# A change to a kernel

A Trainium2 kernel in raw Bass. Each change is traced through the code before it is run; then its result is given, and at the end why.

## The inputs

From the reference program:

~~~python
kernel_name = 'mk_perceiver_d1_seqx_r8_d5b9d4'
~~~

The reference program's inputs, by name, type and shape:

~~~text
x: float32 [16, 64, 256]
ctx_2048: float32 [16, 1601, 256]
L0_xattn_ln_w: float32 [256]
L0_xattn_ln_b: float32 [256]
L0_xattn_wq: float32 [2048, 256]
L0_xattn_wq_scale: float32 []
L0_xattn_q_in_scale: float32 [256]
L0_xattn_wqx: float32 [2048, 256]
L0_xattn_wqx_scale: float32 []
L0_xattn_qx_in_scale: float32 [256]
L0_xattn_wk: float32 [1024, 256]
L0_xattn_wk_scale: float32 []
L0_xattn_k_in_scale: float32 [256]
L0_xattn_wv: float32 [1024, 256]
L0_xattn_wv_scale: float32 []
L0_xattn_v_in_scale: float32 [256]
L0_xattn_w_kv_x: float32 [2048, 256]
L0_xattn_qln_w: float32 [128]
L0_xattn_qln_b: float32 [128]
L0_xattn_kln_w: float32 [128]
L0_xattn_kln_b: float32 [128]
L0_xattn_qxln_w: float32 [128]
L0_xattn_qxln_b: float32 [128]
L0_xattn_kxln_w: float32 [128]
L0_xattn_kxln_b: float32 [128]
L0_xattn_wproj: float32 [256, 4096]
L0_xattn_proj_w_scale: float32 []
L0_xattn_proj_in_scale: float32 []
L0_xattn_proj_smooth: float32 [4096]
L0_attn_attn_norm_w: float32 [256]
L0_attn_ffn_norm_w: float32 [256]
L0_attn_qkv_w: float32 [768, 256]
L0_attn_o_w: float32 [256, 256]
L0_attn_ffn_up_w: float32 [1024, 256]
L0_attn_ffn_down_w: float32 [256, 512]
L0_ffn_gate_w: float32 [704, 256]
L0_ffn_up_w: float32 [704, 256]
L0_ffn_down_w: float32 [256, 704]
L0_ffn_gate_s: float32 [704]
L0_ffn_up_s: float32 [704]
L0_ffn_down_s: float32 [256]
~~~

## The kernel

This version passes the check below. Parts that the changes do not touch are left out, as marked.

~~~python
from contextlib import ExitStack
import numpy as np
import concourse.bass as bass
from concourse import mybir
ALU = mybir.AluOpType
ACT = mybir.ActivationFunctionType
F32 = mybir.dt.float32
F16 = mybir.dt.float16
BF16 = mybir.dt.bfloat16
I32 = mybir.dt.int32
U16 = mybir.dt.uint16
X = mybir.AxisListType.X
P = 128
B, S, C = 16, 64, 256
KC = C // P
G, HPG, D = 8, 2, 128
NH = G * HPG
BT = P // S
TILES = B // BT
T = B * S
L = 1601
CH = -(-L // P)
LP = CH * P
# ... lines 24 to 27 left out
INT_ROUND = 1.5 * 2.0 ** 23
# ... lines 29 to 31 left out
class Chain:
    def __init__(self, eng, sem, total, turn, base=0):
        self.eng, self.sem, self.total, self.turn, self.base, self.n = eng, sem, total, turn, base, 0
    def done(self, ins):
        ins.then_inc(self.sem, 1)
        self.n += 1
        self.eng.wait_ge(self.sem, self.turn * self.total + self.base + self.n)
# ... lines 39 to 43 left out
def rsqrt(eng, chain, out, v, tmp):
    chain.done(eng.tensor_scalar(out.bitcast(I32), v.bitcast(I32), -0.5, RSQRT_SEED, ALU.mult, ALU.add))
    for _ in range(3):
        chain.done(eng.tensor_tensor(tmp, out, out, ALU.mult))
        chain.done(eng.scalar_tensor_tensor(tmp, tmp, -0.5, v, ALU.mult, ALU.mult))
        chain.done(eng.scalar_tensor_tensor(out, tmp, 1.5, out, ALU.add, ALU.mult))
RSQRT_OPS = 10
def products(pe, out, lhs, rhs, start, stop, parts=((0, 0), (0, 1), (1, 0))):
    for n, (i, j) in enumerate(parts):
        last = pe.matmul(out, lhs[i], rhs[j], start=start and n == 0, stop=stop and n == len(parts) - 1)
    return last
EXACT_LEFT = ((0, 0), (0, 1))
def attend_self_and_cross(nc, a, scr_q, scr_core, scr_x):
    with ExitStack() as cross_sems, ExitStack() as self_sems, ExitStack() as ctx:
        ident = ctx.enter_context(nc.sbuf_tensor("a_ident", [P, P], F32))
        early = ExitStack()
        def sb(name, shape, dt=F32):
            return early.enter_context(nc.sbuf_tensor("a_" + name, shape, dt))
        def sem(name):
            used.append(self_sems.enter_context(nc.semaphore("a_" + name)))
            return used[-1]
        used = []
        NW = [NH * D, NH * D, G * D, G * D]
# ... lines 67 to 70 left out
        wst_own = sb("wst", [P, 2, KC, 1024])
# ... lines 72 to 86 left out
        wst = [wst_own[:, 0], wst_own[:, 1], qT[:], qxf[:].rearrange("p u n -> p (u n)").rearrange("p (k n) -> p k n", k=KC)]
# ... lines 88 to 94 left out
        hv = sb("hv", [P, 8])
        rin = sb("rin", [P, 2, 4])
        wsc = sb("wsc", [P, 6])
        smooth = sb("smooth", [P, 2 * NH])
# ... lines 99 to 110 left out
        wst_ready = [sem(f"wst_ready{n}") for n in range(4)]
        ident_ready = sem("ident_ready")
# ... lines 113 to 124 left out
        whi_ready = sem("whi_ready")
        wlo_ready = sem("wlo_ready")
# ... lines 127 to 207 left out
        def unit_dst(u):
            _, _, h, kind = unit_heads(u)
# ... lines 210 to 228 left out
        SPT = 8
        SPB = SPT // BT
        STEPS = SPB * B
        KU = 7
        REM = L - 1536
        A_CH = 4
        TPB = 3
        late = ctx.enter_context(ExitStack())
        def xsb(name, shape, dt=F32):
            return late.enter_context(nc.sbuf_tensor("x_" + name, shape, dt))
        def xsem(name):
            return cross_sems.enter_context(nc.semaphore("x_" + name))
        stage = xsb("stage", [P, 2, 7 * C])
        ctxT = [xsb("ctxT0", [P, 2, KC, LP], F16)]
        sq = xsb("sq", [P, 2, 512])
        xhv = xsb("hv", [P, 8])
        xsmooth = xsb("smooth", [P, 2 * NH])
        wm = xsb("wm", [P, G])
        ss = xsb("ss", [P, 2 * CH])
        rk = xsb("rk", [P, 2 * CH])
        tk = xsb("tk", [P, 2 * CH])
        m1 = xsb("m1", [P, 2])
        m2 = xsb("m2", [P, 2])
        negm = xsb("negm", [P, 2])
        ls = xsb("ls", [P, 2, 2])
        rl = xsb("rl", [P, 2])
        xsb("gap0", [P, (32768 - 27648 - 4096 - 576) // 4])
        kraw = xsb("kraw", [P, 2 * CH, D])
        kn = xsb("kn", [P, 2 * CH, D])
        ctxp = [xsb("ctxp0", [P, 2, CH, C], F16)]
        kf = xsb("kf", [P, 4, 512])
        on = xsb("on", [P, 2, C])
        onT = xsb("onT", [P, 2, C], F16)
        srem = xsb("srem", [P, 2, REM])
        xsb("gap1", [P, (86016 - 32768 - 3 * 13312 - 8192 - 2048 - 1024 - 520) // 4])
        xkT = [xsb("kT0", [P, 2, 2, LP], F16)]
        ctxT.append(xsb("ctxT1", [P, 2, KC, LP], F16))
        ctxp.append(xsb("ctxp1", [P, 2, CH, C], F16))
        xkT.append(xsb("kT1", [P, 2, 2, LP], F16))
        wv = xsb("wv", [P, 2, KC, G * D], F16)
        qs = xsb("qs", [P, BT, 2, NH * S], F16)
        pb = xsb("pb", [P, 2, LP])
        xpt = xsb("pt", [P, 2, 2, LP], F16)
        xy = xsb("y", [P, NH * S])
        xys = xsb("ys", [P, 2, NH * S], BF16)
        wvst = [xy[:], xys[:].rearrange("p b n -> p (b n)").bitcast(F32)]
        xyb = xsb("yb", [P, NH * S], BF16)
        xeb = xsb("eb", [P, NH * S], U16)
        xyf = xsb("yf", [P, NH * S], BF16)
        catx = xsb("catx", [P, NH, P], F16)
# ... lines 279 to 284 stand in the diff
        ox = late.enter_context(nc.psum_tensor("x_ox", [P, 512], F32))
        ready = xsem("ready")
        wkst_ready = [xsem(f"wst_ready{n}") for n in range(2)]
# ... lines 288 to 298 left out
        ctx_ready = xsem("ctx_ready")
        ctxT_ready = xsem("ctxT_ready")
        kc_filled = xsem("kc_filled")
# ... lines 302 to 319 left out
        pv_done = xsem("pv_done")
# ... lines 321 to 325 left out
        xo_filled = xsem("xo_filled")
        xy_ready = xsem("y_ready")
# ... lines 328 to 333 stand in the diff
            return isinstance(t, int) and t == TILES - 1
        ORDER = [("m", 0), ("sr", 0), ("sc", 0), ("oa", -2), ("pv", -1, 0), ("tr", 0), ("tr", 1), ("pv", -1, 1),
# ... lines 336 to 351 left out
        K_ORDER = [o[1] for o in ORDER if o[0] == "m"]
# ... lines 353 to 378 left out
        def wait_tp(pe, t, j, o):
# ... lines 380 to 388 left out
            pe.wait_ge(kf_ready, KU)
        def chunks(i):
            return range(2 * i, min(2 * i + 2, CH))
        def pieces(rows, half, slot):
# ... lines 393 to 397 left out
            else:
                for i in range(4):
                    lo, hi = L * i // 4, L * (i + 1) // 4
# ... lines 401 to 408 left out
        def _(sp):
            sp.dma_start(xs[:], a["x"].rearrange("(t p) c -> p t c", p=P)).then_inc(in_ready, 16)
            sp.dma_start(vec[:], a["vec"]).then_inc(vec_ready, 16)
            sp.dma_start(hv[:], a["head_vec"]).then_inc(vec_ready, 16)
            sp.dma_start(wsc[:], a["scales"].partition_broadcast(P)).then_inc(vec_ready, 16)
            sp.dma_start(smooth[:], a["smooth"]).then_inc(vec_ready, 16)
            n = 0
            for m, name in enumerate(["wqxT", "wqT", "wkT", "wvT"]):
                for c in range(NW[m] // 1024):
                    if n >= 4:
                        sp.wait_ge(wlo_ready, n - 3)
                    sp.dma_start(wst[n % 4], a[name].rearrange("(k p) n -> p k n", p=P)[:, :, c * 1024:(c + 1) * 1024]
                                 ).then_inc(wst_ready[n % 4], 16)
# ... lines 422 to 433 left out
            def load_rows(b, half):
                dst = stage[:, half, 0:(7 if half == 0 else 5) * C].rearrange("p (c n) -> p c n", n=C)
                src = a["ctx"][bass.ds(b, 1)].rearrange("o l n -> (o l) n")
                lo, hi = (0, 7) if half == 0 else (7, 12)
                sp.dma_start(dst, src[lo * P:hi * P, :].rearrange("(c p) n -> p c n", p=P)).then_inc(stage_ready[half], 16)
                if half:
                    sp.dma_start(stage[0:L - 12 * P, 1, 5 * C:6 * C], src[12 * P:L, :]).then_inc(stage_ready[half], 16)
            def load_features(b, half):
                src = a["ctxT"][bass.ds(b, 1)].rearrange("o c l -> (o c) l")
                sp.dma_start(stage[:, half, 0:L], src[half * P:(half + 1) * P, :]).then_inc(stage_ready[half], 16)
# ... lines 444 to 447 left out
            sp.wait_ge(wlo_ready, 4)
# ... lines 449 to 453 left out
            sp.dma_start(xhv[:], a["head_vec"]).then_inc(ready, 16)
            sp.dma_start(xsmooth[:], a["smooth"]).then_inc(ready, 16)
# ... lines 456 to 468 left out
            for half in range(2):
                sp.wait_ge(ctx_ready, 4 * half + 4)
# ... lines 471 to 478 left out
            def steps(t):
                for j in range(SPT):
                    jj, b = j % SPB, t * BT + j // SPB
                    if jj < 2 and not (is_last(t) and j >= SPB):
                        sp.wait_ge(ctxT_ready, (b + 1) * 8 + 4 * jj + 4)
                        load_rows(b + 1, jj)
                    if jj >= 2 and not is_last(t):
                        sp.wait_ge(ctx_ready, (b + 1) * 8 + 4 * (jj - 2) + 4)
# ... lines 487 to 492 left out
                        store(t - 1)
# ... lines 494 to 499 stand in the diff
                             ).then_inc(xstored, 16)
            steps(0)
            for t in range(1, TILES - 1):
                steps(t)
# ... lines 504 to 509 stand in the diff
        def _(gp):
            gp.memset(ident[:], 0.0).then_inc(ident_ready, 1)
            gp.wait_ge(ident_ready, 1)
            gp.affine_select(out=ident[:], in_=ident[:], compare_op=ALU.not_equal, fill=1.0, base=0,
                             pattern=[[-1, P]], channel_multiplier=1).then_inc(ident_ready, 1)
            gp.memset(pp[:], 0.0).then_inc(ident_ready, 1)
            def split_queries(T):
                for i in range(4):
# ... lines 518 to 521 left out
                    hi, lo = (qxT[:, part, :, 4 * i * S:(4 * i + 4) * S].rearrange("p b (h s) -> p h b s", s=S)
                              for part in range(2))
                    gp.tensor_scalar(hi, src, 1.0, 0.0, ALU.mult, ALU.add).then_inc(pool, 1)
                    gp.wait_ge(pool, T * 4 + i + 1)
                    gp.tensor_tensor(lo, src, hi, ALU.subtract).then_inc(qx_parts, 1)
# ... lines 527 to 531 left out
            def low_weights(n):
                for k in range(KC):
                    gp.wait_ge(wide_ready, KC * (n - 4) + k + 1)
                    gp.tensor_tensor(weights(1, k, n * 1024, (n + 1) * 1024), wst[n % 4][:, k],
                                     weights(0, k, n * 1024, (n + 1) * 1024), ALU.subtract).then_inc(wvk_ready, 1)
# ... lines 537 to 547 left out
            def convert(rows, half, b, slot, loads, n):
# ... lines 549 to 552 left out
                gp.tensor_scalar(hi, src, 1.0, 0.0, ALU.mult, ALU.add).then_inc(ctx_hi, 1)
                return hi, lo, src
            def convert_piece(rows, half, b, slot, loads, n, hi_count):
                hi, lo, src = convert(rows, half, b, slot, loads, n)
                gp.wait_ge(ctx_hi, hi_count)
                gp.tensor_tensor(lo, src, hi, ALU.subtract).then_inc(ctx_ready if rows else ctxT_ready, 1)
            def split_unit(JK, j, i):
                cs = chunks(i)
                n = len(cs) * P
                gp.wait_ge(kf_ready, JK * KU + i + 1)
# ... lines 563 to 567 left out
                gp.tensor_scalar(dst[0], src, 1.0, 0.0, ALU.mult, ALU.add).then_inc(khi_ready, 1)
                gp.wait_ge(khi_ready, JK * KU + i + 1)
                gp.tensor_tensor(dst[1], src, dst[0], ALU.subtract).then_inc(kT_ready, 1)
            def low_keys(n):
                gp.wait_ge(wk_wide, n + 1)
                gp.tensor_tensor(wk[:, 1, n], wkst[n], wk[:, 0, n], ALU.subtract).then_inc(wk_ready, 1)
            def clear_pads(slot, rows):
                for p in range(2):
                    if rows:
                        gp.memset(ctxp[slot][64:P, p, CH - 1, :], 0.0).then_inc(pads_ready, 1)
                    else:
                        gp.memset(ctxT[slot][:, p, :, L:LP], 0.0).then_inc(pads_ready, 1)
# ... lines 580 to 615 left out
            for A_ in range(2):
                gp.memset(pb[:, A_, L:LP], 0.0).then_inc(pads_ready, 1)
# ... lines 618 to 626 left out
            def first_step(j, between, behind):
                for kind, n in POOL_ORDER:
                    if kind == "k":
                        split_unit(j + 1, j + 1, n)
                    else:
# ... lines 632 to 637 stand in the diff
                        first_step(j, (second_features, second_rows)[j], (second_features, second_rows)[j])
                        continue
                    JK = t * SPT + j + 1
                    jj, b = j % SPB, t * BT + j // SPB
                    rows = jj < 2
                    convert_here = (rows and not (is_last(t) and j >= SPB)) or (not rows and not is_last(t))
                    half = jj % 2
                    slot = (j // SPB + 1) % 2 if rows else (j // SPB) % 2
                    for kind, n in POOL_ORDER:
                        if kind == "k" and has(t, j, ("tr", n)):
                            split_unit(JK, j + 1, n)
                        if kind == "c" and convert_here:
                            if n == 0 and not (is_first(t) and j < 2):
                                if rows:
                                    gp.wait_ge(pv_done, b * 8)
                            if n == 0 and not rows:
                                gp.wait_ge(kc_filled, (b + 1) * SPB * KU)
                            per_b = 3 if half else 2
# ... lines 656 to 661 stand in the diff
            steps(TILES - 1)
        @block.scalar
        def _(act):
            act.wait_ge(vec_ready, 16 * 4)
            def high_weights(n, ks=range(KC)):
                m = [0, 0, 1, 1, 2, 3][n]
                act.wait_ge(wst_ready[n % 4], 16 * (n // 4 + 1))
                for k in ks:
                    act.activation(weights(0, k, n * 1024, (n + 1) * 1024), wst[n % 4][:, k], ACT.Copy,
                                   scale=vec[:, k, 2 + m:3 + m]).then_inc(whi_ready, 1)
                    if n >= 4:
                        act.activation(wst[n % 4][:, k], wst[n % 4][:, k], ACT.Copy, scale=vec[:, k, 2 + m:3 + m]
# ... lines 674 to 696 left out
            def head(t, u):
# ... lines 698 to 702 left out
                act.activation(unit_dst(u), tr[:, bank].rearrange("p (h b s) -> p h b s", h=4, b=BT), ACT.Identity,
                               scale=hv[:, col:col + 1], bias=hv[:, 4 + col:5 + col]).then_inc(turned, 1)
# ... lines 705 to 708 left out
            def high_probs(t, j):
                wait_filled(act, t, ("p", j))
                act.activation(pt[:, 4 * j:4 * j + 4, :].rearrange("p u n -> p (u n)"), tr[:, bank_of(("p", j))],
                               ACT.Copy).then_inc(pt_ready, 1)
# ... lines 713 to 747 left out
            def parts_of_weights(n):
                act.wait_ge(setup, n + 1)
                act.activation(wk[:, 0, n], wkst[n], ACT.Copy, scale=WSCALE)
                act.activation(wkst[n], wkst[n], ACT.Copy, scale=WSCALE).then_inc(wk_wide, 1)
            def high_outputs():
                act.wait_ge(core_ready, TILES)
                act.wait_ge(wv_loaded, 32)
                for n in range(2):
                    act.activation(wv[:, 0, n], wvst[n], ACT.Copy, scale=WSCALE).then_inc(wvhi_ready, 1)
            def raw_keys(t, JK, jk, i):
                at = K_ORDER.index(i)
                u = JK * KU + at
                n = len(chunks(i)) * 2 * P
                act.wait_ge(kc_filled, u + 1)
# ... lines 762 to 768 left out
                act.activation(sq[:, (jk * KU + at) % 2, 0:n], src, ACT.Square).then_inc(sq_ready, 1)
            def keep_k(JK, jk, i, bank):
# ... lines 771 to 775 left out
                act.activation(kf[:, (jk * KU + i) % 4, 0:n], tp[:, bank, 0:n], ACT.Identity, scale=xhv[:, 3:4],
                               bias=xhv[:, 7:8]).then_inc(kf_ready, 1)
            def work(t, j, o):
# ... lines 779 to 786 left out
                elif kind == "sr":
                    act.wait_ge(sr_filled, J * 2 + o[1] + 1)
                    act.activation(srem[:, o[1]], tp[:, tp_bank(j, o), 0:REM], ACT.Copy).then_inc(sr_ready, 1)
# ... lines 790 to 851 left out
        def _(pe):
# ... lines 853 to 859 left out
            def project(T, bank):
                m = min(bank // 4, 2) if bank < HU else 3
                if isinstance(T, int) and T == 0:
                    pe.wait_ge(xq_ready, KC * (m + 1))
                    if bank < 8:
                        pe.wait_ge(wlo_ready, bank // 2 + 1)
                    else:
                        pe.wait_ge(wvk_ready, KC)
                wait_proj_bank(pe, T, bank)
                for k in range(KC):
                    last = products(pe, pr[:, proj_bank(T, bank)], [rounded(m)[:, k, T * P:(T + 1) * P]],
                                    [weights(i, k, bank * 512, (bank + 1) * 512) for i in range(2)],
                                    k == 0, k == KC - 1, EXACT_LEFT)
                last.then_inc(proj_done, 1)
            def fill(t, u):
# ... lines 875 to 908 left out
            def project_k(JK, jk, i):
                at = K_ORDER.index(i)
# ... lines 911 to 1037 left out
        def _(v):
# ... lines 1039 to 1065 left out
            def quantise(c, at, n, kept=None):
                at = slice(at, at + n)
# ... lines 1068 to 1136 left out
            def square_sum(JK, jk, i):
                n = len(chunks(i)) * 2
                at = K_ORDER.index(i)
# ... lines 1140 to 1158 left out
            def normalise_keys(JK, half):
# ... lines 1160 to 1163 left out
                lo, hi = (0, 2 * A_CH) if half == 0 else (2 * A_CH, 2 * CH)
# ... lines 1165 to 1167 left out
            def work(t, j, o):
# ... lines 1169 to 1187 left out
                elif kind == "pt":
# ... lines 1189 to 1191 left out
                    v.tensor_tensor(xpt[:, A_, 1, i * 512:i * 512 + n], tp[:, tp_bank(j, o), 0:n],
                                    xpt[:, A_, 0, i * 512:i * 512 + n], ALU.subtract).then_inc(ptlo_ready, 1)
                elif kind == "on":
# ... lines 1195 to 1198 left out
                    v.wait_ge(pv_done, J * 2 + o[1] + 1)
                    v.tensor_scalar(on[:, A_], ox[:, 0:C], rl[:, A_:A_ + 1], None, ALU.mult).then_inc(on_ready, 1)
                elif kind == "oa":
                    v.wait_ge(onThi_ready, J * 2 + o[1] + 1)
                    v.tensor_tensor(onT[:, 1], tp[:, tp_bank(j, o), 0:C], onT[:, 0], ALU.subtract).then_inc(onT_ready, 1)
# ... lines 1204 to 1214 left out
            def quantise_out(t, J, j, n):
# ... lines 1216 to 1218 left out
                else:
                    v.wait_ge(q_chain, SETUP_Q + (t * BT + j // SPB - 1) * QUANT + n)
# ... lines 1221 to 1228 left out
                else:
# ... lines 1230 to 1233 left out
                    v.tensor_tensor(catx[:].rearrange("p h (b s) -> p b h s", b=BT)[:, slot],
                                    xy[:].rearrange("p (h s) -> p h s", s=S), xyf[:].rearrange("p (h s) -> p h s", s=S),
                                    ALU.subtract).then_inc(cat_ready, 1)
                    return
                ins.then_inc(q_chain, 1)
            def attend(t, c):
                for j in range(2):
# ... lines 1241 to 1243 left out
                    v.tensor_tensor(sm[:, 8 * j:8 * j + 8, :], src, mx[:, 8 * j:8 * j + 8].unsqueeze(2).to_broadcast([P, 8, S]),
                                    ALU.subtract).then_inc(sub_ready, 1)
# ... lines 1246 to 1310 left out
            v.tensor_tensor(mg[:], yf[:], yb[:], ALU.add).then_inc(core_rounded, 1)
# ... lines 1312 to 1324 left out
            steps(TILES - 1)
            for o in (("oa", -2), ("ob", -2), ("on", -1), ("oa", -1), ("ob", -1)):
                work(TILES - 1, SPT, o)
            for n in range(5):
                quantise_out(TILES - 1, STEPS + 1, SPT + 1, n)
def finish(nc, a, scr_core, scr_x, out):
    HD = C // NH
    NB = 8
    BL = S // NB
    INTER = 512
    FF = 704
# ... lines 1336 to 1340 left out
    HQ = NH // QH
# ... lines 1342 to 1347 left out
    with ExitStack() as ctx:
        def sb(name, shape, dt=F32):
# ... lines 1350 to 1358 stand in the diff
        prod = area[:, 5120:5120 + PAIRS * W]
        ob = area[:, 7424:7936].rearrange("p (t n) -> p t n", t=BL)
        flow = sb("flow", [P, 4352])
        tern_raw = flow[:, 0:3072]
# ... lines 1363 to 1365 left out
        tern = sb("tern", [P, 3072], F16)
        wup = sb("wup", [P, KC, 2 * INTER])
# ... lines 1368 to 1372 left out
        gate_up_s = back[:, 0:2 * FF]
# ... lines 1374 to 1380 stand in the diff
        pscale = sb("pscale", [P, 1])
        wabs = sb("wabs", [P, 3])
        wmean = sb("wmean", [P, 3])
        winv = sb("winv", [P, 3])
        cat = sb("cat", [P, NCAT, 2 * NH, P], F16)
        xr = sb("xr", [P, TILES, C])
        yy = sb("yy", [P, TILES, C])
# ... lines 1388 to 1394 stand in the diff
        b16 = sb("b16", [P, 2, C], F16)
        u16 = sb("u16", [P, 2, INTER], F16)
        aT = sb("aT", [P, 2 * C], F16)
        bT = sb("bT", [P, 2 * C], F16)
        uT = sb("uT", [P, 2 * INTER], F16)
        nT = sb("nT", [P, 2 * C])
        fT = sb("fT", [P, 2 * C])
        qkv = [sb(f"qkv{n}", [P, 2, 3 * C]) for n in range(2)]
# ... lines 1403 to 1414 left out
        ps = ctx.enter_context(nc.psum_tensor("f_ps", [P, 8, 512], F32))
# ... lines 1416 to 1419 left out
        tw_ready = sem("tw_ready")
# ... lines 1421 to 1435 stand in the diff
        act_chain = sem("act_chain")
# ... lines 1437 to 1455 left out
        QKV, OW, DW = 0, KC * 3 * C, KC * 3 * C + KC * C
        TERN = [(QKV, KC * 3 * C, 3 * C * C), (OW, KC * C, C * C), (DW, 4 * C, C * INTER)]
# ... lines 1458 to 1466 stand in the diff
                for half, scr in enumerate((scr_core, scr_x)):
                    sp.dma_start(cat[:, t % NCAT, half * NH:(half + 1) * NH, :].rearrange("p h n -> p (h n)"), scr[t]
# ... lines 1469 to 1490 left out
                sp.dma_start(cx[u % 2], scr_ctx[u].rearrange("(l p) n -> p l n", p=P)).then_inc(cx_in[u % 2], 16)
# ... lines 1492 to 1503 stand in the diff
                         ).then_inc(tw_ready, 16)
# ... lines 1505 to 1510 stand in the diff
            sp.dma_start(rope[:], a["rope"]).then_inc(vec_ready, 16)
# ... lines 1512 to 1532 left out
            for n in range(2):
                sp.wait_ge(stored[n], UNITS // 2 * 16)
        @block.gpsimd
        def _(gp):
            gp.memset(ident[:], 0.0).then_inc(ident_ready, 1)
            gp.wait_ge(ident_ready, 1)
            gp.affine_select(out=ident[:], in_=ident[:], compare_op=ALU.not_equal, fill=1.0, base=0,
                             pattern=[[-1, P]], channel_multiplier=1).then_inc(ident_ready, 1)
            gp.wait_ge(ident_ready, 2)
# ... lines 1542 to 1555 stand in the diff
                gp.tensor_tensor(wgu[:, k], wgu[:, k], gate_up_s, ALU.mult).then_inc(folded, 1)
            gp.tensor_tensor(wdn[:, 0:FC - 1], wdn[:, 0:FC - 1], down_s.unsqueeze(1).to_broadcast([P, FC - 1, C]), ALU.mult
                             ).then_inc(folded, 1)
            w = FF - (FC - 1) * P
# ... lines 1560 to 1569 stand in the diff
                    act.activation(yy[:, 2 * u + l], xr[:, 2 * u + l], ACT.Identity, scale=v1[:, l, 0:1], bias=v1[:, l, 2:3]
                                   ).then_inc(yy_ready, 1)
# ... lines 1572 to 1579 left out
            def a_turned(u):
# ... lines 1581 to 1583 left out
                act.activation(aT[:], turned[:, 0:C].bitcast(F16), ACT.Copy).then_inc(aT_ready, 1)
# ... lines 1585 to 1597 left out
            def b_turned(u):
# ... lines 1599 to 1601 left out
                act.activation(bT[:], turned[:, 0:C].bitcast(F16), ACT.Copy).then_inc(bT_ready, 1)
# ... lines 1603 to 1609 left out
            def n_turned(u):
# ... lines 1611 to 1613 left out
                act.activation(nT[:], turned, ACT.Copy).then_inc(nT_ready, 1)
            def gate_tanh(u):
                for l in range(2):
# ... lines 1617 to 1619 left out
                    act.activation(ee[:, l, 0:INTER], big[l][:, 0:INTER], ACT.Tanh, scale=0.5).then_inc(e_ready, 1)
            def u_turned(u):
# ... lines 1622 to 1624 left out
                act.activation(uT[:], turned.bitcast(F16), ACT.Copy).then_inc(uT_ready, 1)
# ... lines 1626 to 1632 left out
            def f_turned(u):
# ... lines 1634 to 1636 left out
                act.activation(fT[:], turned, ACT.Copy).then_inc(fT_ready, 1)
# ... lines 1638 to 1641 left out
            def p_turned(u, l):
# ... lines 1643 to 1645 left out
                act.activation(pT[:, l, 0:5 * P], big[l][:, 0:5 * P], ACT.Copy).then_inc(pT_ready, 1)
                act.activation(pT[0:64, l, 5 * P:], big[l][0:64, 5 * P:6 * P], ACT.Copy).then_inc(pT_ready, 1)
# ... lines 1648 to 1654 left out
            for r in range(-1, UNITS):
# ... lines 1656 to 1678 left out
                if r + 1 < UNITS:
                    gate_tanh(r + 1)
                    u_turned(r + 1)
        @block.tensor
        def _(pe):
            pe.wait_ge(ident_ready, 4)
            def project(t):
                pe.wait_ge(cat_in[t % NCAT], 32 * (t // NCAT + 1))
# ... lines 1687 to 1696 stand in the diff
                for l in range(2):
                    for k in range(n):
                        ins = pe.transpose(dst[:, (l * n + k) * P:(l * n + k + 1) * P], src[:, l, k * P:(k + 1) * P], ident16[:])
                ins.then_inc(filled, 1)
            def turn32(src, filled):
                for l in range(2):
                    for k in range(KC):
                        ins = pe.transpose(turned[:, (l * KC + k) * P:(l * KC + k + 1) * P], src[:, l, k * P:(k + 1) * P], ident[:])
# ... lines 1705 to 1712 left out
            def qkv_matmul(u):
                pe.wait_ge(aT_ready, u + 1)
                if u == 0:
                    pe.wait_ge(tern_ready, 1)
# ... lines 1717 to 1733 left out
            def o_matmul(u):
                pe.wait_ge(bT_ready, u + 1)
                if u == 0:
                    pe.wait_ge(tern_ready, 3)
# ... lines 1738 to 1795 left out
            def p_turn(u, l):
                pe.wait_ge(p_ready, 2 * u + l + 1)
                for k in range(FC):
                    w = min(P, FF - k * P)
                    ins = pe.transpose(big[l][0:w, k * P:(k + 1) * P], hf[:, l, k * P:k * P + w], ident[:])
# ... lines 1801 to 1809 left out
                if l:
                    ins.then_inc(fo_done, 1)
# ... lines 1812 to 1820 stand in the diff
            project(5)
            a_turn(1)
            qkv_matmul(1)
            project(6)
            project(7)
# ... lines 1826 to 1849 left out
                    u_turn(r + 1)
                    down_matmul(r + 1)
# ... lines 1852 to 1873 stand in the diff
                c.done(ins)
# ... lines 1875 to 1878 left out
                for l in range(2):
                    ins = v.tensor_scalar(hq[:, l, 0:n], src[:, l, 0:n], s4[:, l, 1:2], INT_ROUND, ALU.mult, ALU.add)
                c.done(ins)
                for l in range(2):
                    v.tensor_scalar(dst[:, l, 0:n], hq[:, l, 0:n], INT_ROUND, 127.0, ALU.subtract, ALU.min).then_inc(ready, 1)
# ... lines 1884 to 1898 left out
            def absorb(u):
                if u == 0:
                    v.wait_ge(x_in, 16)
# ... lines 1902 to 1981 left out
            def add_output(u):
                v.wait_ge(o_done, u + 1)
                for l in range(2):
                    v.scalar_tensor_tensor(yy[:, 2 * u + l], narrow[:, l * C:(l + 1) * C], sb1[:, l, 2:3], yy[:, 2 * u + l],
                                           ALU.mult, ALU.add).then_inc(y2_ready, 1)
# ... lines 1987 to 2004 left out
            def add_down(u):
# ... lines 2006 to 2013 left out
                statistics(xr[:, pair], v3, norm2_ready)
            def mix(u, l):
# ... lines 2016 to 2018 left out
                c.done(v.scalar_tensor_tensor(ee[:, l], ee[:, l], 1.0, big[l][:, 0:FF], ALU.add, ALU.mult))
                v.scalar_tensor_tensor(hf[:, l], ee[:, l], 0.5, big[l][:, FF:2 * FF], ALU.mult, ALU.mult).then_inc(p_ready, 1)
            def leave(u):
                v.wait_ge(fo_done, u + 1)
                if u >= 2:
                    v.wait_ge(stored[u % 2], 16 * (u // 2))
# ... lines 2025 to 2030 stand in the diff
                quantise_x(u)
# ... lines 2032 to 2070 left out
                    gate(r + 1)
def build(nc, a, out):
    scr_q = nc.dram_tensor("scr_q", (TILES, P, 2 * BT * NH * S), F16, kind="Internal").ap()
    scr_core = nc.dram_tensor("scr_core", (TILES, P, NH * P), F16, kind="Internal").ap()
    scr_x = nc.dram_tensor("scr_x", (TILES, P, NH * P), F16, kind="Internal").ap()
    attend_self_and_cross(nc, a, scr_q, scr_core, scr_x)
    finish(nc, a, scr_core, scr_x, out)
def rope_table():
    hd = C // NH
    inv = np.float32(1.0) / np.float32(10000.0) ** (np.arange(0, hd, 2, dtype=np.float32) / np.float32(hd))
    pos = (np.arange(P)[:, None] % 8 * 8 + np.arange(8)[None, :]).astype(np.float32)
    ang = (pos[:, :, None] * inv).astype(np.float32)
    cos, sin = np.cos(ang), np.sin(ang)
    return np.stack([np.concatenate([cos, cos], 2), np.concatenate([-sin, sin], 2)], 1).astype(np.float32)
_INS = {
    "x": lambda i: i["x"].reshape(T, C),
    "ctx": lambda i: i["ctx_2048"],
    "ctxT": lambda i: i["ctx_2048"].transpose(0, 2, 1),
# ... lines 2089 to 2126 left out
~~~

## The check

Each version is built for the chip and then run in the instruction-level simulator with its race detector on. The run must end, and the outputs must be finite and agree with the reference within bounds. A version can fail by a data race, a semaphore race, a deadlock, NaN or inf, wrong values, a read of memory that it has not written, or a refusal by the build. The simulator fills memory that was never written with NaN and refuses most reads of bytes that still belong to an earlier tile.

## Change 1, to the kernel above

~~~diff
--- before.py
+++ after.py
@@ -279,6 +279,11 @@
         xsb("gap2", [P, 704])
         wk = xsb("wk", [P, 2, KC, G * D], F16)
         wkst = [stage[:, n, 0:1024] for n in range(2)]
+        flat = stage[:].rearrange("p a n -> p (a n)")
+        wpst = flat[:, 3072:3584].rearrange("p (h n) -> p h n", n=C)
+        wp_unit = [flat[:, n * 1024:(n + 1) * 1024].bitcast(F16) for n in range(3)] + [
+            ctxT[0][:].rearrange("p a k n -> p (a k n)")[:, n * 2048:(n + 1) * 2048] for n in range(3)] + [
+            ctxp[0][:].rearrange("p a c n -> p (a c n)")[:, n * 2048:(n + 1) * 2048] for n in range(2)]
         tp = late.enter_context(nc.psum_tensor("x_tp", [P, TPB, 512], F32))
         kc = late.enter_context(nc.psum_tensor("x_kc", [P, 512], F32))
         s3 = late.enter_context(nc.psum_tensor("x_s3", [P, 1536], F32))
@@ -328,6 +333,9 @@
         q_chain = xsem("q_chain")
         cat_ready = xsem("cat_ready")
         xstored = xsem("xstored")
+        wpst_ready = xsem("wpst_ready")
+        wphi_ready = xsem("wphi_ready")
+        wplo_ready = xsem("wplo_ready")
         def is_first(t):
             return isinstance(t, int) and t == 0
         def is_last(t):
@@ -494,6 +502,16 @@
                     if j == 5 and not is_last(t):
                         sp.wait_ge(sc_done, t * 16 + 8)
                         load_q(t + 1, 0)
+                    if is_last(t) and 2 <= j < 6:
+                        for n in range(4):
+                            load_projection(4 * (j - 2) + n)
+            def load_projection(n):
+                if n == 0:
+                    sp.wait_ge(ctx_ready, 8 * B)
+                else:
+                    sp.wait_ge(wplo_ready, n)
+                sp.dma_start(wpst, a["wprojT"].rearrange("(h p) n -> p h n", p=P)[:, 2 * n:2 * n + 2, :]
+                             ).then_inc(wpst_ready, 16)
             def store(t):
                 sp.wait_ge(cat_ready, (t + 1) * BT)
                 sp.dma_start(scr_x[bass.ds(t, 1)].rearrange("o p n -> (o p) n"), catx[:].rearrange("p h n -> p (h n)")
@@ -504,6 +522,7 @@
             steps(TILES - 1)
             store(TILES - 1)
             sp.wait_ge(xstored, TILES * 16)
+            sp.wait_ge(wplo_ready, 16)
             for s in used:
                 sp.sem_clear(s)
         @block.gpsimd
@@ -632,6 +651,17 @@
                         between(0, n)
                 for n in range(4):
                     behind(1, n)
+            def split_projection(n):
+                hi, lo = (wp_unit[2 * (n // 4) + part][:, n % 4 * 512:(n % 4 + 1) * 512].rearrange("p (h n) -> p h n", n=C)
+                          for part in range(2))
+                gp.wait_ge(wpst_ready, 16 * (n + 1))
+                if n == 4:
+                    gp.wait_ge(kc_filled, (B - 1) * SPB * KU)
+                if n == 12:
+                    gp.wait_ge(pv_done, (B - 1) * G)
+                gp.tensor_scalar(hi, wpst, 1.0, 0.0, ALU.mult, ALU.add).then_inc(wphi_ready, 1)
+                gp.wait_ge(wphi_ready, n + 1)
+                gp.tensor_tensor(lo, wpst, hi, ALU.subtract).then_inc(wplo_ready, 1)
             def steps(t):
                 for j in range(SPT):
                     if is_first(t) and j < 2:
@@ -656,6 +686,8 @@
                             loads = (4 if half else 3) + b * per_b + ((2 if half else 1) if rows else per_b)
                             hi_count = 24 + b * 16 + jj * 4 + n + 1
                             convert_piece(rows, half, b, slot, loads, n, hi_count)
+                        if kind == "c" and is_last(t) and 2 <= j < 6:
+                            split_projection(4 * (j - 2) + n)
             steps(0)
             for t in range(1, TILES - 1):
                 steps(t)
@@ -1350,9 +1382,12 @@
             return ctx.enter_context(nc.sbuf_tensor("f_" + name, shape, dt))
         def sem(name):
             return ctx.enter_context(nc.semaphore("f_" + name))
-        wpj = sb("wpj", [P, 2, 2 * NH, C], F16)
+        ident = sb("ident", [P, P])
+        wpj = [sb(f"wpj{n}", [P, 8, C], F16) for n in range(3)]
+        hn = sb("hn", [P, 2, C])
+        wpj += [sb(f"wpj{n + 3}", [P, 8, C], F16) for n in range(3)]
         area = sb("area", [P, 8192])
-        wst = [area[:, n * 2048:(n + 1) * 2048] for n in range(4)]
+        wpj += [sb(f"wpj{n + 6}", [P, 8, C], F16) for n in range(2)]
         bq = [area[:, n * 1536:(n + 1) * 1536].rearrange("p (t n) -> p t n", t=BL) for n in range(2)]
         qr = area[:, 3072:4096].rearrange("p (t n) -> p t n", t=BL)
         sw = area[:, 4096:5120].rearrange("p (t n) -> p t n", t=BL)
@@ -1374,7 +1409,6 @@
         cx = [back[:, n * 512:(n + 1) * 512].rearrange("p (l n) -> p l n", l=2) for n in range(2)]
         outb = [back[:, (n + 2) * 512:(n + 3) * 512].rearrange("p (l n) -> p l n", l=2) for n in range(2)]
         rope = sb("rope", [P, 2, BL, HD])
-        ident = sb("ident", [P, P])
         ident16 = sb("ident16", [P, P], F16)
         ones = sb("ones", [P, P])
         scl = sb("scl", [P, 6])
@@ -1388,7 +1422,6 @@
         h1 = sb("h1", [P, 2, C])
         hq = sb("hq", [P, 2, INTER])
         hg = sb("hg", [P, 2, INTER])
-        hn = sb("hn", [P, 2, C])
         hl = sb("hl", [P, 2, C])
         junk = sb("junk", [P, 2, C], BF16)
         a16 = sb("a16", [P, 2, C], F16)
@@ -1421,15 +1454,11 @@
         scl_ready = sem("scl_ready")
         x_in = sem("x_in")
         w_ready = sem("w_ready")
-        wst_ready = [sem(f"wst_ready{n}") for n in range(4)]
         cat_in = [sem(f"cat_in{n}") for n in range(NCAT)]
-        whi_ready = sem("whi_ready")
-        wlo_ready = sem("wlo_ready")
         ident_ready = sem("ident_ready")
         abs_ready = sem("abs_ready")
         sum_filled = sem("sum_filled")
         winv_ready = sem("winv_ready")
-        tern_chain = sem("tern_chain")
         tern_ready = sem("tern_ready")
         folded = sem("folded")
         dve = sem("dve")
@@ -1458,9 +1487,6 @@
         block = ctx.enter_context(nc.Block("f_blk"))
         @block.sync
         def _(sp):
-            def load_weights(n):
-                sp.dma_start(wst[n].rearrange("p (h n) -> p h n", n=C),
-                             a["wprojT"].rearrange("(h p) n -> p h n", p=P)[:, 8 * n:8 * n + 8, :]).then_inc(wst_ready[n], 16)
             def load_cat(t):
                 if t >= NCAT:
                     sp.wait_ge(proj_done, t - NCAT + 1)
@@ -1492,12 +1518,7 @@
             def store(u):
                 sp.wait_ge(out_ready, u + 1)
                 sp.dma_start(out.rearrange("(u l p) c -> u p l c", p=P, l=2)[u], outb[u % 2]).then_inc(stored[u % 2], 16)
-            load_weights(0)
             load_cat(0)
-            for n in range(1, 4):
-                load_weights(n)
-            sp.dma_start(scl[:], a["scales"].partition_broadcast(P)).then_inc(scl_ready, 16)
-            sp.dma_start(xr[:], a["x"].rearrange("(t p) c -> p t c", p=P)).then_inc(x_in, 16)
             sp.dma_start(tern_raw[:, QKV:OW].rearrange("p (k n) -> p k n", k=KC), a["qkv_wT"].rearrange("(k p) n -> p k n", p=P)
                          ).then_inc(tw_ready, 16)
             sp.dma_start(tern_raw[:, OW:DW].rearrange("p (k n) -> p k n", k=KC), a["o_wT"].rearrange("(k p) n -> p k n", p=P)
@@ -1505,6 +1526,8 @@
             sp.dma_start(tern_raw[:, DW:].rearrange("p (k n) -> p k n", k=4), a["down_wT"].rearrange("(k p) n -> p k n", p=P)
                          ).then_inc(tw_ready, 16)
             load_cat(1)
+            sp.dma_start(scl[:], a["scales"].partition_broadcast(P)).then_inc(scl_ready, 16)
+            sp.dma_start(xr[:], a["x"].rearrange("(t p) c -> p t c", p=P)).then_inc(x_in, 16)
             load_cat(2)
             sp.dma_start(wrow[:], a["rows"][2 * FF:2 * FF + 3 * C].partition_broadcast(P)).then_inc(vec_ready, 16)
             sp.dma_start(gate_up_s, a["rows"][0:2 * FF].partition_broadcast(P)).then_inc(vec_ready, 16)
@@ -1542,14 +1565,6 @@
             gp.tensor_copy(ident16[:], ident[:]).then_inc(ident_ready, 1)
             gp.memset(ones[:], 1.0).then_inc(ident_ready, 1)
             gp.memset(sc[:], MASKED).then_inc(pads_ready, 1)
-            gp.wait_ge(winv_ready, 1)
-            for n, (at, width, _) in enumerate(TERN):
-                w = tern_raw[:, at:at + width]
-                gp.tensor_scalar(w, w, winv[:, n:n + 1], INT_ROUND, ALU.mult, ALU.add).then_inc(tern_chain, 1)
-                gp.wait_ge(tern_chain, 2 * n + 1)
-                gp.tensor_scalar(w, w, INT_ROUND, 1.0, ALU.subtract, ALU.min).then_inc(tern_chain, 1)
-                gp.wait_ge(tern_chain, 2 * n + 2)
-                gp.tensor_scalar(tern[:, at:at + width], w, -1.0, 0.0, ALU.max, ALU.add).then_inc(tern_ready, 1)
             gp.wait_ge(vec_ready, 16 * 3)
             gp.wait_ge(w_ready, 16 * 5)
             for k in range(KC):
@@ -1560,10 +1575,6 @@
             gp.tensor_tensor(wdn[0:w, FC - 1], wdn[0:w, FC - 1], down_s[0:w], ALU.mult).then_inc(folded, 1)
         @block.scalar
         def _(act):
-            for n in range(4):
-                act.wait_ge(wst_ready[n], 16)
-                act.activation(wpj[:, 0, 8 * n:8 * n + 8, :].rearrange("p h n -> p (h n)"), wst[n], ACT.Copy
-                               ).then_inc(whi_ready, 1)
             def normalise_x(u):
                 act.wait_ge(norm1_ready, u + 1)
                 for l in range(2):
@@ -1687,10 +1698,8 @@
                 if t >= 3:
                     pe.wait_ge(xr_ready, t - 2)
                 for h in range(2 * NH):
-                    if t == 0 and h % 8 == 0:
-                        pe.wait_ge(wlo_ready, h // 8 + 1)
                     ins = products(pe, ps[:, t % 3, 0:C], [cat[:, t % NCAT, h, :]],
-                                   [wpj[:, i, h, :] for i in range(2)], h == 0, h == 2 * NH - 1, EXACT_LEFT)
+                                   [wpj[2 * (h // 8) + i][:, h % 8, :] for i in range(2)], h == 0, h == 2 * NH - 1, EXACT_LEFT)
                 ins.then_inc(proj_done, 1)
             def turn16(src, n, filled):
                 dst = turned[:, 0:n * P].bitcast(F16)
@@ -1812,9 +1821,10 @@
             project(0)
             pe.wait_ge(abs_ready, 1)
             pe.matmul(turned[:, 0:3], ones[:], wabs[:], start=True, stop=True).then_inc(sum_filled, 1)
-            for t in range(1, 4):
+            for t in range(1, 3):
                 project(t)
             pe.wait_ge(winv_ready, 1)
+            project(3)
             a_turn(0)
             qkv_matmul(0)
             project(4)
@@ -1852,22 +1862,28 @@
         @block.vector
         def _(v):
             c = Chain(v, dve, 0, 0)
-            for n in range(4):
-                v.wait_ge(whi_ready, n + 1)
-                v.tensor_tensor(wpj[:, 1, 8 * n:8 * n + 8, :].rearrange("p h n -> p (h n)"), wst[n],
-                                wpj[:, 0, 8 * n:8 * n + 8, :].rearrange("p h n -> p (h n)"), ALU.subtract
-                                ).then_inc(wlo_ready, 1)
-            v.wait_ge(scl_ready, 16)
-            c.done(v.tensor_tensor(pscale[:], scl[:, 4:5], scl[:, 5:6], ALU.mult))
             v.wait_ge(tw_ready, 16 * 3)
             for n, (at, width, _) in enumerate(TERN):
                 ins = v.tensor_reduce(wabs[:, n:n + 1], tern_raw[:, at:at + width], X, ALU.add, apply_absolute_value=True)
             ins.then_inc(abs_ready, 1)
+            v.wait_ge(scl_ready, 16)
+            c.done(v.tensor_tensor(pscale[:], scl[:, 4:5], scl[:, 5:6], ALU.mult))
             def ternary_scales():
                 v.wait_ge(sum_filled, 1)
                 for n, (at, width, count) in enumerate(TERN):
                     c.done(v.tensor_scalar(wmean[:, n:n + 1], turned[:, n:n + 1], 1.0 / count, TINY, ALU.mult, ALU.max))
                 v.reciprocal(winv[:], wmean[:]).then_inc(winv_ready, 1)
+                v.wait_ge(winv_ready, 1)
+            def ternary(parts):
+                both = [(n, TERN[n][0], TERN[n][0] + TERN[n][1]) for n in parts]
+                for n, lo, hi in both:
+                    ins = v.tensor_scalar(tern_raw[:, lo:hi], tern_raw[:, lo:hi], winv[:, n:n + 1], INT_ROUND, ALU.mult, ALU.add)
+                c.done(ins)
+                for n, lo, hi in both:
+                    ins = v.tensor_scalar(tern_raw[:, lo:hi], tern_raw[:, lo:hi], INT_ROUND, 1.0, ALU.subtract, ALU.min)
+                c.done(ins)
+                for n, lo, hi in both:
+                    v.tensor_scalar(tern[:, lo:hi], tern_raw[:, lo:hi], -1.0, 0.0, ALU.max, ALU.add).then_inc(tern_ready, 1)
             def quantise(src, n, which, s4, dst, ready):
                 for l in range(2):
                     ins = v.tensor_reduce(s4[:, l, 0:1], src[:, l, 0:n], X, ALU.max, apply_absolute_value=True)
@@ -2025,6 +2041,7 @@
                 v.tensor_tensor(outb[u % 2], narrow.rearrange("p (l n) -> p l n", l=2), xr[:, 2 * u:2 * u + 2], ALU.add
                                 ).then_inc(out_ready, 1)
             ternary_scales()
+            ternary(range(3))
             for u in range(2):
                 absorb(u)
                 enter(u)
~~~

### Trace

**Step 1. Hunks, in order.**
- Attend: `flat`, `wpst` and eight `wp_unit` views over `stage`, `ctxT[0]`, `ctxp[0]`; semaphores `wpst_ready`, `wphi_ready`, `wplo_ready`.
- SP: last tile, j 2..5, four `load_projection` each; a tail wait `wplo_ready` 16.
- Pool: `split_projection` and its call under kind "c".
- Finish allocation: `ident` first, `wpj` as eight tensors with `hn` and `area` between them; `wst` gone.
- Finish semaphores: seven removed.
- SP: wproj loads removed, `scl` and `xr` loads moved behind `load_cat(1)`.
- Pool: ternary block removed. ACT: high weights removed.
- PE: new `wpj` indices, `wlo_ready` wait removed, `project(3)` behind `winv_ready`.
- DVE: low weights removed, `pscale` moved, `ternary` added and called.

**Step 2. Do indices agree?** n = 0..15 loads heads 2n, 2n+1; `wpst` holds 512 floats = 2 x 256. It goes to unit 2(n//4)+part, columns (n%4)*512. PE reads `wpj[2 * (h // 8) + i][:, h % 8, :]`. For n=0, heads 0,1 are in units 0/1, slots 0,1. For n=6, heads 12,13 are in units 2/3, slots 4,5. For n=15, heads 30,31 are in units 6/7, slots 6,7. All agree. The bitcast turns 1024 floats into 2048 F16, which is 8 x 256.

**Step 3. Do addresses agree across the two functions?** Everything rests on this, since finish never writes `wpj`. Attend: `ident` 0..512, `stage` 14336 bytes to 14848, `ctxT0` 13312 to 28160, `sq` 4096 to 32256. Units 0..2 start at 512, 4608, 8704; `wpst` is 12800..14848; units 3..5 start at 14848, 18944, 23040.
Finish: `ident` to 512, `wpj0..2` to 12800, `hn` 2048 to 14848, `wpj3..5` to 27136, `area` 32768 to 59904, `wpj6` at 59904, `wpj7` at 64000.
`ctxp0` must be at 59904. The small tensors are 32+128+32+3*104+3*8+16+8 = 552 bytes, yet `gap0` assumes 576. With no alignment `ctxp0` would be 24 bytes low, at 59880. 552 rounded up to a multiple of 32 is 576, and `gap0` is 448 = 14*32, so an allocator that starts such a tensor on a 32-byte multiple yields 32256+576+448 = 33280, and after `kraw` and `kn` 59904. `gap1` counts `srem` as a raw 520, which fits sizes of a multiple of 8 being placed without padding. The passing constant 576 and the new layout meet exactly. The alignment rule is not printed, nor is the close of `early`; this stays a residual doubt, though the constants fit together.

**Step 4. Is `stage` free at n=0?** In t=7, b=14 for j 0..3. Rows of batch 15 are the last loads (j=0,1); features of batch 15 were loaded in t=6. `sp.wait_ge(ctx_ready, 8 * B)` is 128, eight per batch over 16 batches, each increment on a low-part subtraction that reads `stage`. So every conversion has ended, and no later load targets `stage`. Pool writes units 0..2 only after `wpst_ready`, which follows that wait.

**Step 5. `ctxT[0]` at n=4 (unit 3).** Features of batch 15 use slot (7//4)%2 = 1, so slot 0 holds batch 14. Its readers are key steps JK 56..59. `kc_filled` ≥ 15*4*7 = 420 covers JK 0..59 at 7 units each. JK 59 is issued at j=1 (JK = 58+j); Pool waits at j=3. Unit 2 lies in `stage` and needs no more. Units 4 and 5 follow the same wait.

**Step 6. `ctxp[0]` at n=12.** Batch 15 rows went to slot (0+1)%2 = 1. Batch 14 is read by J 56..59; `pv_done` reaches 2*60 = 120 = (B-1)*G with J=59, done at j=4 through `("pv", -1, 3)`. Pool waits at j=5. Nothing of j=4 needs Pool's j=5 work, so the wait is met.

**Step 7. Handshake on `wpst`.** Load n waits `wplo_ready` n; the low subtraction n comes after `wphi_ready` n+1, so both reads have ended. One DMA is in flight at a time, so 16*(n+1) can only mean load n landed; the Trainium skill's page on DMA bandwidth and descriptors warns about two in flight sharing a semaphore, which does not arise here. The high part is waited on before the low part reads it.

**Step 8. Can SP block others?** SP at j=2 needs `wplo_ready` 3, supplied by Pool in j=2. At j=3, load 5 needs n=4, hence `kc_filled` 420 from PE's j=1. Could `store(t-1)` or the second `load_q` be behind a projection load while Pool needs it? Store of tile 6 is needed by `catx` writes around j=5, and Pool's j 2..4 does not depend on those. Lines 487 to 492 are left out, so the exact place of `load_q` is unseen; SP runs behind Pool by at most one load in each step. Does Pool visit "c" with n 0..3? `hi_count` advances `jj * 4 + n + 1`, so four per step. In j 2..5 of the last tile `convert_here` is false, so the two uses do not mix.

**Step 9. End of attend.** `wplo_ready` 16 gates SP before the clears, so all units are written. The self semaphores are cleared as before. New semaphores: three in attend, seven fewer in finish.

**Step 10. Does finish overwrite units?** `hn` covers only the old `wpst`, `area` covers old `ctxT0` tail, `sq`, small tensors, `kraw` and `kn`. `ident` sits on 0..512. No printed DMA or memset names `wpj`. Total size is unchanged: 8*4096 = 32768 equals the old `wpj`.

**Step 11. Ternary on DVE.** `ternary_scales` ends with `v.wait_ge(winv_ready, 1)`, so the [P,1] scalar is not read stale. Pass 1 is followed by `c.done(ins)` on the last of three; the queue is strict FIFO, and each next pass starts after that wait. In-place operands coincide exactly, so the partial-overlap hazard of the two-port mode in the skill's page on VectorE perf modes is absent. `tern_ready` still rises three times in the order n = 0,1,2, matching PE's waits 1 and 3. The arithmetic is that of the Pool version. Later DVE writes into `flow` come behind; other engines' gates on it are not touched by the diff.

**Step 12. PE and DVE order.** PE: `project(0)`, sum matmul, `project(1)`, `project(2)`, wait `winv_ready`, `project(3)` needing `xr_ready` 1. DVE: abs, `pscale`, scales, ternary, then `absorb(0)`. The scales need only `sum_filled`; `absorb(0)` takes the first pair of tiles, already projected. No cycle. `turned` is read by DVE before `a_turn(0)` through the kept `winv_ready` wait. `scl` and `x` loads precede `load_cat(2)`, so even a proj_done wait there cannot hold them.

**Step 13. Pool folding starts earlier.** It still waits `vec_ready` 48 and `w_ready` 80, and touches `wgu`, `wdn` and scales in `back` and `wrow`, none of which came from `winv`. It closes on those two waits.

**Step 14. Weighing.** No fault was followed to a failure. The riskiest access is PE's read of `wpj[6]` and `wpj[7]` over old `ctxp[0]`: time is closed by `gp.wait_ge(pv_done, (B - 1) * G)` and the tail wait of 16, place by the 576 of `gap0`. If the alignment were otherwise, wrong values would come first. The forecast is a pass.

Verdict before the run: it passes the check (chance of passing: 80 in 100).

### Result

The version read memory that it had not written, or went out of bounds.

~~~text
RuntimeError: Attempt to read data for sbuf tensor f_wpj0 (id: 82) accessed memory that's potentially conflicting with
  - x_stage (line 238, 
~~~

## Trying a fix

Step 3 asked only whether addresses meet; ownership is what fails. The message refuses a read of `f_wpj0` because its bytes may conflict with `x_stage`, declared at line 238; the text is cut after that. `split_projection` writes units 0 to 2 through `flat`, a view of `x_stage`, and units 3 to 7 through `x_ctxT0` and `x_ctxp0`. PE then reads them in `finish` through new tensors which no instruction writes, so the bytes still belong to the attend tensors. The `wpj` allocations and the index `wpj[2 * (h // 8) + i]` set this off, and all eight have the slip. The reader has to name the tensors that were written. Returning `wp_unit` cures all eight at once, while the `f_wpj` allocations still reserve the space; a copy would need further traffic.

~~~diff
--- before.py
+++ after.py
@@ -1360,5 +1360,6 @@
             for n in range(5):
                 quantise_out(TILES - 1, STEPS + 1, SPT + 1, n)
-def finish(nc, a, scr_core, scr_x, out):
+    return wp_unit
+def finish(nc, a, scr_core, scr_x, out, wp_unit):
     HD = C // NH
     NB = 8
@@ -1389,4 +1390,5 @@
         area = sb("area", [P, 8192])
         wpj += [sb(f"wpj{n + 6}", [P, 8, C], F16) for n in range(2)]
+        wpj = [w.rearrange("p (h n) -> p h n", n=C) for w in wp_unit]
         bq = [area[:, n * 1536:(n + 1) * 1536].rearrange("p (t n) -> p t n", t=BL) for n in range(2)]
         qr = area[:, 3072:4096].rearrange("p (t n) -> p t n", t=BL)
@@ -2091,6 +2093,6 @@
     scr_core = nc.dram_tensor("scr_core", (TILES, P, NH * P), F16, kind="Internal").ap()
     scr_x = nc.dram_tensor("scr_x", (TILES, P, NH * P), F16, kind="Internal").ap()
-    attend_self_and_cross(nc, a, scr_q, scr_core, scr_x)
-    finish(nc, a, scr_core, scr_x, out)
+    wp_unit = attend_self_and_cross(nc, a, scr_q, scr_core, scr_x)
+    finish(nc, a, scr_core, scr_x, out, wp_unit)
 def rope_table():
     hd = C // NH
~~~

Writer and reader now use the same tensors, and each view still gives PE eight heads of 256 F16 values. The space total is unchanged. The risk is a view used after its tensor's context closed, or an ownership test that counts whole tensors, since `f_hn` and `f_area` overwrite other parts of `x_stage` and `x_ctxT0`. A test by bytes lets both stand. The address match of step 3 must also hold, or a later finish tensor would overwrite a unit. Chance of passing: 77 in 100.

The patched version failed with a data race.

~~~text
RaceCondition: Single-core race (core 0)
READ(x_ctxp0) without proper synchronization with prior op WRITE(f_flow) that updates f_tw_ready to 16, but this READ only waited on f_tw_ready >= 0. The prior op is SDMA packets on HWDGE queue of SP (qSPDynamicHW) engines 0,1,2,3,4,5,6,7,8,9,10,11,12,13,14,15 (#155 on engine 0).
Prior Instruction I-39096 :  SP DMACopy out=[dt.float32@f_flow_set:[[4352, 128], [768, 2], [1, 768]]] in=[dt.float32@in_qkv_wT_set:[[768, 128], [98304, 2], [1, 768]]] queue=qSPDynamicHW mode=Copy oob_is_err=True cce_op=AluOpType.bypass single_packet=False ant_dge_precooked=True  update:S[f_tw_ready]+=16
[cut]
~~~

### A second try, on top of the first

The ownership refusal is gone, and a placement fault it hid now shows. PE's read of `x_ctxp0` meets the first QKV load into `f_flow`, which PE never awaits (`f_tw_ready` >= 0). Counted from the code, `f_flow` starts at 68096, and units 6 and 7 must lie at 59904 to 68096. The ten small tensors in front of `kraw` hold 552 bytes; `gap0` allows 576. Likely each is padded to 32 bytes, 736 together. Then `ctxp0` starts at 60064, and unit 7 ends 160 bytes inside `flow`. Change 1's layout, exact to the byte, set this off. A wait would only order an overwrite of weights that `project(7)` still needs. One 1024-byte tensor, cut into views, fixes `ctxp0` at 59904; `gap1` gains 160 bytes to keep later tensors in place.

~~~diff
--- before.py
+++ after.py
@@ -242,16 +242,16 @@
         ctxT = [xsb("ctxT0", [P, 2, KC, LP], F16)]
         sq = xsb("sq", [P, 2, 512])
-        xhv = xsb("hv", [P, 8])
-        xsmooth = xsb("smooth", [P, 2 * NH])
-        wm = xsb("wm", [P, G])
-        ss = xsb("ss", [P, 2 * CH])
-        rk = xsb("rk", [P, 2 * CH])
-        tk = xsb("tk", [P, 2 * CH])
-        m1 = xsb("m1", [P, 2])
-        m2 = xsb("m2", [P, 2])
-        negm = xsb("negm", [P, 2])
-        ls = xsb("ls", [P, 2, 2])
-        rl = xsb("rl", [P, 2])
-        xsb("gap0", [P, (32768 - 27648 - 4096 - 576) // 4])
+        small = xsb("small", [P, (32768 - 27648 - 4096) // 4])
+        xhv = small[:, 0:8]
+        xsmooth = small[:, 8:40]
+        wm = small[:, 40:48]
+        ss = small[:, 48:48 + 2 * CH]
+        rk = small[:, 80:80 + 2 * CH]
+        tk = small[:, 112:112 + 2 * CH]
+        m1 = small[:, 144:146]
+        m2 = small[:, 152:154]
+        negm = small[:, 160:162]
+        ls = small[:, 168:172].rearrange("p (a b) -> p a b", b=2)
+        rl = small[:, 176:178]
         kraw = xsb("kraw", [P, 2 * CH, D])
         kn = xsb("kn", [P, 2 * CH, D])
@@ -261,5 +261,5 @@
         onT = xsb("onT", [P, 2, C], F16)
         srem = xsb("srem", [P, 2, REM])
-        xsb("gap1", [P, (86016 - 32768 - 3 * 13312 - 8192 - 2048 - 1024 - 520) // 4])
+        xsb("gap1", [P, (86016 - 32768 - 3 * 13312 - 8192 - 2048 - 1024 - 520 + 160) // 4])
         xkT = [xsb("kT0", [P, 2, 2, LP], F16)]
         ctxT.append(xsb("ctxT1", [P, 2, KC, LP], F16))
~~~

`ctxp0` now starts at 33280 plus two times 13312, which is 59904, whatever the padding of small tensors, so unit 7 ends where `flow` begins. The views take 178 of 256 floats. Risks: `kraw` to `srem` move 160 bytes down against the early tensors, left-out lines may need tensor handles rather than views, and the race test may compare whole tensors. The padding is inferred from the collision, so a pass is probable but not sure. Chance of passing: 66 in 100.

The patched version passed the check.

The run confirms the two patches together, not the 32-byte padding; it was not run on a chip. They cure both faults and keep the change, but the place still rests on matching layouts. Printed lines show eleven small tensors, not "ten". "PE never awaits" is too strong: `pe.wait_ge(abs_ready, 1)` after `project(0)` follows the vector engine's `v.wait_ge(tw_ready, 16 * 3)`; only the reads of `project(0)` lack that order. The closing of `early` is a left-out line.

## Why change 1 failed

The first rule comes from the stated check: most reads of bytes belonging to an earlier tensor are refused when made through a new one. Before the change, `act.activation(wpj[:, 0, ...` and the vector engine's subtraction into `wpj[:, 1, ...` wrote the very tensor that PE read.

The runs showed a second fault, of place. A view whose tensor is no longer reserved holds its values only while nothing else is written on its bytes. The reservation in `finish` has to cover the view's true address, and a sum of tensor sizes gives that address only if padding is counted. Before the change `finish` filled `wpj` itself, so its place relative to attend's tensors did not matter.

For the first reported pair a chip would likely read the right bytes: `ident` ends at 512 in both layouts, `stage` starts there if `early` is closed first (that line is not printed), and `sp.wait_ge(wplo_ready, 16)` orders the writes. For units 6 and 7 it would not, if the inferred padding holds: in change 1 `wpj[6]` and `wpj[7]` start 160 bytes before the units they stand for, and with the first patch, which reads the units at their true place, the load into `flow` replaces the last 160 bytes of unit 7. Not run on a chip.

The trace in hindsight. Step 3 found the decisive fact, "finish never writes `wpj`", and then asked only whether the addresses agree. It assumed that equal bytes make the read legal, although the check text says the simulator "refuses most reads of bytes that still belong to an earlier tile". Step 10, "No printed DMA or memset names `wpj`", counted the same absence as safety. It also took the addresses of step 3 as given and did not look at `flow`, whose load meets the end of unit 7 once `ctxp0` lies higher.

Step 3's sum for `ctxp0` is also weaker than stated. Reaching 576 rests on rounding the total of 552 only once; padding every small tensor gives more. The second run bore the doubt out as a race with the load into `flow`, and the patched version passed once those tensors shared one allocation. Step 14 named place as a risk for `wpj[6]` and `wpj[7]`, rightly for the second fault, but expected wrong values rather than a refusal and then a race.

The totals of the timing steps 4 to 7, 128, 420 and 120, match the printed waits.

To carry over. When a change hands data from one allocation scope to the next by matching addresses, check that the reader uses the tensor that was written, and that its bytes, with padding counted, stay clear of every later write until the last read; matching byte offsets alone do not satisfy this checker.
